# A change to a kernel

A Trainium2 kernel in Tile for eight cores. Each change is traced through the code before it is run; then its result is given, and at the end why.

## The inputs

From the reference program:

~~~python
kernel_name = 'mk_perceiver_d1_seqx_r4_2c4d3d'
~~~

The reference program's inputs, by name, type and shape, before any split over the cores:

~~~text
x: bfloat16 [32, 64, 256]
ctx_1024: bfloat16 [32, 1601, 256]
fside_1x16xSxS2_0: bfloat16 [1, 16, 64, 1601]
L0_xattn_wq: bfloat16 [256, 16, 16]
L0_xattn_bq: bfloat16 [16, 16]
L0_xattn_wk: bfloat16 [256, 16, 16]
L0_xattn_bk: bfloat16 [16, 16]
L0_xattn_wv: bfloat16 [256, 16, 16]
L0_xattn_bv: bfloat16 [16, 16]
L0_xattn_wo: bfloat16 [16, 16, 256]
L0_xattn_bo: bfloat16 [256]
L0_attn_Wq: bfloat16 [256, 2048]
L0_attn_Wk: bfloat16 [256, 256]
L0_attn_Wv: bfloat16 [256, 256]
L0_attn_Wg: bfloat16 [256, 96]
L0_attn_Wo: bfloat16 [2048, 256]
L0_ffn_W_router: bfloat16 [256, 8]
L0_ffn_b_router: bfloat16 [8]
L0_ffn_W1: bfloat16 [8, 256, 1024]
L0_ffn_b1: bfloat16 [8, 1024]
L0_ffn_W2: bfloat16 [8, 1024, 256]
L0_ffn_b2: bfloat16 [8, 256]
~~~

## The kernel

This version passes the check below.

~~~python
import contextlib
import numpy as np
import ml_dtypes
from concourse import bass, mybir
BF = mybir.dt.bfloat16
F32 = mybir.dt.float32
ACT = mybir.ActivationFunctionType
ALU = mybir.AluOpType
AX = mybir.AxisListType
NB = 4
S = 64
D = 256
LK = 1601
NKT = 13
KEYS0 = [k * 128 for k in range(12)] + [LK - 128]
EPS = 1e-5
NRING = 5
FILL = [2900] * 15 + [3700] * 13
def input_shard_spec():
    every = ("core_a", "core_b", "hbm")
    return {"x": (every, None, None), "ctx_1024": (every, None, None)}
def _constants():
    ident = np.eye(128, dtype=np.float32)
    r = np.arange(128)
    qmask = np.stack([((r % 64) // 16 == hh) * 0.25 for hh in range(4)], 1)
    em = np.stack([((r // 16) % 2 == e) * 1.0 for e in range(2)], 1)
    tail = (r >= 128 - (LK - 1536)).astype(np.float32)[:, None]
    key, b = r % 64, r // 64
    q = np.arange(64)
    cm = np.zeros((128, 2, 64), np.float32)
    for bb in range(2):
        cm[:, bb, :] = (b[:, None] == bb) & (q[None, :] >= key[:, None])
    mean = np.stack([(b == bb) / 64.0 for bb in range(2)], 1)
    sel = np.zeros((128, 2, 2, 128), np.float32)
    for bb in range(2):
        for rr in range(2):
            sel[63 + 64 * bb, bb, rr, 64 * rr : 64 * rr + 64] = 1.0
    cols = np.concatenate([qmask, em, tail], 1).astype(np.float32)
    big = np.concatenate(
        [ident, cm.reshape(128, -1), mean, sel.reshape(128, -1)], 1
    ).astype(ml_dtypes.bfloat16)
    return cols, big
def kernel(tc, ins, outs):
    nc = tc.nc
    PE, ACTE, DVE, POOL, SP = nc.tensor, nc.scalar, nc.vector, nc.gpsimd, nc.sync
    out = outs[0]
    x_d = ins["x"].rearrange("b s d -> (b s) d")
    ctx_d = ins["ctx_1024"]
    bias_d = ins["fside_1x16xSxS2_0"].rearrange("o h q k -> (o h q) k")
    cols_np, big_np = _constants()
    cols_d = nc.inline_tensor(cols_np, name="kc_cols")
    big_d = nc.inline_tensor(big_np, name="kc_big")
    with contextlib.ExitStack() as st:
        cp = st.enter_context(tc.sbuf_pool(name="consts", bufs=1))
        wp = st.enter_context(tc.sbuf_pool(name="work", bufs=2))
        lgp = st.enter_context(tc.psum_pool(name="lgp", bufs=2))
        avp = st.enter_context(tc.psum_pool(name="avp", bufs=1))
        pp = st.enter_context(tc.psum_pool(name="pp", bufs=3))
        st.enter_context(tc.manual_schedule(engines={mybir.EngineType.PE}))
        def ppt(shape, dt=F32):
            return pp.tile(shape, dt, name="pp_t", tag="pp")
        def wide(shape, dt=F32):
            return lgp.tile(shape, dt, name="lg", tag="lg")
        def wload(name, ap, shape, eng=SP):
            t = cp.tile(shape, BF, name=name)
            eng.dma_start(out=t[:], in_=ap)
            return t
        def w2d(n):
            a = ins[n]
            return a.rearrange("d h k -> d (h k)") if len(a.shape) == 3 else a
        def tpm(n):
            return w2d(n).rearrange("(t p) m -> p t m", p=128)
        ctxT = {}
        def load_ctx(b):
            t = wp.tile([128, 2, NKT * 128], BF, name="ctxT", tag="ctxT")
            SP.dma_start_transpose(out=t[:, :, 0:1536], in_=ctx_d[b, 0:1536, :])
            SP.dma_start_transpose(out=t[:, :, 1536:1664], in_=ctx_d[b, LK - 128 : LK, :])
            ctxT[b] = t
        big = cp.tile([128, big_np.shape[1]], BF, name="big")
        x_sb = cp.tile([128, 2, D], BF, name="x_sb")
        cols = cp.tile([128, cols_np.shape[1]], F32, name="cols")
        eb = cp.tile([128, NKT, 1024], BF, name="eb", tag="eb")
        wk0 = wload("wk0", tpm("L0_xattn_wk"), [128, 2, 256], ACTE)
        ACTE.dma_start(out=x_sb[:], in_=x_d.rearrange("(h p) d -> p h d", p=128))
        load_ctx(0)
        ACTE.dma_start(out=big[:], in_=big_d[:, :])
        wq0 = wload("wq0", tpm("L0_xattn_wq"), [128, 2, 256], ACTE)
        ACTE.dma_start(out=cols[:], in_=cols_d[:, :])
        ident = big[:, 0:128]
        cmask = big[:, 128:256].rearrange("p (b q) -> p b q", b=2)
        meanc = big[:, 256:258]
        selc = big[:, 258:770].rearrange("p (b r m) -> p b r m", b=2, r=2)
        stage = cp.tile([70, 128], BF, name="stage")
        POOL.dma_start(out=stage[0:64, :], in_=ins["L0_ffn_b1"].rearrange("e (c p) -> (e c) p", p=128))
        for i, n in enumerate(("L0_xattn_bk", "L0_xattn_bq")):
            v = ins[n].rearrange("(g c h) k -> c g (h k)", g=2, c=2)
            POOL.dma_start(
                out=stage[64 + 2 * i : 66 + 2 * i, :].rearrange("c (g r) -> c g r", g=2), in_=v
            )
        POOL.dma_start(out=stage[68:70, :], in_=ins["L0_xattn_bv"].rearrange("(a h) k -> a (h k)", a=2))
        wv = wload("wv", tpm("L0_xattn_wv"), [128, 2, 256], POOL)
        def load_bias(k, n):
            k0 = KEYS0[k]
            SP.dma_start_transpose(out=eb[:, k : k + n, :], in_=bias_d[:, k0 : k0 + 128 * n])
        load_bias(0, 2)
        load_bias(2, 4)
        load_ctx(1)
        load_bias(6, 6)
        load_bias(12, 1)
        wo = wload("wo", ins["L0_xattn_wo"].rearrange("(a h) k f -> (h k) a f", a=2), [128, 2, 256])
        bo = wload("bo", ins["L0_xattn_bo"].rearrange("(o f) -> o f", o=1), [1, 256])
        load_ctx(2)
        aWk = wload("aWk", tpm("L0_attn_Wk"), [128, 2, 256])
        aWv = wload("aWv", tpm("L0_attn_Wv"), [128, 2, 256])
        aWg = wload("aWg", tpm("L0_attn_Wg"), [128, 2, 96])
        aWq = wload("aWq", tpm("L0_attn_Wq"), [128, 2, 2048])
        aWo = wload("aWo", ins["L0_attn_Wo"].rearrange("(m p) f -> p m f", p=128), [128, 16, 256])
        fWr = wload("fWr", tpm("L0_ffn_W_router"), [128, 2, 8])
        fbr = wload("fbr", ins["L0_ffn_b_router"].rearrange("(o f) -> o f", o=1), [1, 8])
        fb2 = wload("fb2", ins["L0_ffn_b2"][:, :], [8, 256])
        load_ctx(3)
        w1_v = ins["L0_ffn_W1"].rearrange("e (t p) f -> e p t f", p=128)
        w2_v = ins["L0_ffn_W2"].rearrange("e (c p) f -> e p c f", p=128)
        Wt = {}
        def load_expert(key, e):
            w1 = wp.tile([128, 2, 1024], BF, name="W1", tag="W1", bufs=NRING)
            w2 = wp.tile([128, 8, 256], BF, name="W2", tag="W2", bufs=NRING)
            SP.dma_start(out=w1[:], in_=w1_v[e])
            SP.dma_start(out=w2[:], in_=w2_v[e])
            Wt[key] = (w1, w2)
        for e in range(NRING):
            load_expert((0, e), e)
        ones = cp.tile([128, 128], BF, name="ones")
        DVE.memset(ones[:], 1.0)
        epsc = cp.tile([128, 2], F32, name="epsc")
        DVE.memset(epsc[:, 0:1], EPS)
        DVE.memset(epsc[:, 1:2], -0.5)
        wk = cp.tile([128, 2, 2, 128], BF, name="wk")
        wq = cp.tile([128, 2, 2, 128], BF, name="wq")
        for dst, src in ((wk, wk0), (wq, wq0)):
            for t in range(2):
                DVE.tensor_copy(
                    dst[:, t].rearrange("p c (g r) -> p c g r", g=2),
                    src[:, t].rearrange("p (g c r) -> p c g r", g=2, c=2))
        bcol = cp.tile([128, 70], F32, name="bcol")
        b1c = lambda e, c: bcol[:, e * 8 + c : e * 8 + c + 1]
        bkc = lambda c: bcol[:, 64 + c : 65 + c]
        bqc = lambda c: bcol[:, 66 + c : 67 + c]
        bvc = lambda c: bcol[:, 68 + c : 69 + c]
        tailm = cols[:, 6:7]
        def layernorm(xt, name):
            stt = wp.tile([128, 6], F32, name=name + "s", tag="ln_s")
            mv = wp.tile([128, 2], F32, name=name + "m", tag="ln_m")
            DVE.bn_stats(stt[:], xt)
            DVE.bn_aggr(mv[:], stt[:])
            ln = wp.tile([128, 2], F32, name=name + "l", tag="ln_l")
            POOL.tensor_tensor(ln[:, 0:1], mv[:, 1:2], epsc[:, 0:1], ALU.add)
            POOL.tensor_tensor(ln[:, 1:2], ln[:, 0:1], epsc[:, 1:2], ALU.pow)
            return mv[:, 0:1], ln[:, 1:2]
        def to_T(xn, name):
            tp = ppt([128, 2, 128], BF)
            for t in range(2):
                PE.transpose(tp[:, t, :], xn[:, 128 * t : 128 * t + 128], ident)
            r = wp.tile([128, 2, 128], BF, name=name, tag="xnT")
            DVE.tensor_copy(r[:], tp[:])
            return r
        Qb = cp.tile([128, 2, 4, 4, 64], BF, name="Qb")
        def queries(h):
            mean, rstd = layernorm(x_sb[:, h, :], "ln1")
            xn = wp.tile([128, D], BF, name="xn1", tag="xn")
            DVE.tensor_scalar(xn[:], x_sb[:, h, :], mean, rstd, ALU.subtract, ALU.mult)
            xnT = to_T(xn, "xn1T")
            for c in range(2):
                qp = ppt([128, 128])
                for t in range(2):
                    PE.matmul(qp[:], lhsT=wq[:, t, c], rhs=xnT[:, t, :], start=t == 0, stop=t == 1)
                for hh in range(4):
                    DVE.tensor_scalar(
                        Qb[:, c, 2 * h : 2 * h + 2, hh, :],
                        qp[:].rearrange("p (b q) -> p b q", b=2),
                        bqc(c), cols[:, hh : hh + 1], ALU.add, ALU.mult,
                    )
        def exp_bias(k):
            ACTE.activation(eb[:, k, :], eb[:, k, :], ACT.Exp)
            if k == NKT - 1:
                DVE.tensor_scalar(eb[:, k, :], eb[:, k, :], tailm, None, ALU.mult)
        ctxo = cp.tile([128, 2, 2, NB, 64], BF, name="ctxo")
        KTs, Vs = {}, {}
        def project(b):
            cT = ctxT[b]
            KT = wp.tile([128, 2, NKT * 128], BF, name="KT", tag="KT", bufs=3)
            V = wp.tile([128, NKT, 256], BF, name="V", tag="V", bufs=3)
            KTs[b], Vs[b] = KT, V
            for n0 in range(0, NKT * 128, 512):
                n = min(512, NKT * 128 - n0)
                for c in range(2):
                    kp = ppt([128, 512])
                    for t in range(2):
                        PE.matmul(
                            kp[:, :n], lhsT=wk[:, t, c], rhs=cT[:, t, n0 : n0 + n],
                            start=t == 0, stop=t == 1,
                        )
                    DVE.tensor_scalar(KT[:, c, n0 : n0 + n], kp[:, :n], bkc(c), None, ALU.add)
                    yield 2 * n
                for k in range(n0 // 128, (n0 + n) // 128, 2):
                    m = min(2, NKT - k)
                    vp = ppt([128, 2, 256])
                    for j in range(m):
                        for t in range(2):
                            PE.matmul(
                                vp[:, j, :], lhsT=cT[:, t, (k + j) * 128 : (k + j + 1) * 128],
                                rhs=wv[:, t, :], start=t == 0, stop=t == 1,
                            )
                    if (k // 2) % 2:
                        ACTE.activation(V[:, k : k + m, :], vp[:, :m, :], ACT.Copy)
                    else:
                        DVE.tensor_copy(V[:, k : k + m, :], vp[:, :m, :])
                    yield 512 * m
        def logits(b, k):
            KT = KTs[b]
            lg = wide([128, 2, 512])
            for c in range(2):
                for g in range(2):
                    PE.matmul(
                        lg[:, g, 256 * c : 256 * c + 256],
                        lhsT=KT[64 * g : 64 * g + 64, c, k * 128 : k * 128 + 128],
                        rhs=Qb[64 * g : 64 * g + 64, c, b, :, :],
                        start=True, stop=True,
                    )
            E_t = wp.tile([128, 1024], BF, name="E_t", tag="E", bufs=4)
            ACTE.activation(E_t[:], lg[:].rearrange("p a n -> p (a n)"), ACT.Exp)
            eng = POOL if k % 4 == 2 else DVE
            eng.tensor_tensor(E_t[:], E_t[:], eb[:, k, :], ALU.mult)
            return E_t
        avs = {}
        def weighted(b, k, E_t):
            V = Vs[b]
            P_t = E_t[:].rearrange("p (a i n) -> p a i n", a=2, i=4)
            if k == 0:
                avs[b] = avp.tile([128, 2, 2, 2, 64], F32, name="av", tag="av")
            av = avs[b]
            for a in range(2):
                for i in range(4):
                    PE.matmul(
                        av[32 * i : 32 * i + 32, 0, a],
                        lhsT=V[:, k, (4 * a + i) * 32 : (4 * a + i) * 32 + 32],
                        rhs=P_t[:, a, i, :],
                        start=(k == 0 and a == 0), stop=k == NKT - 1, skip_group_check=True,
                    )
            for i in range(4):
                PE.matmul(
                    av[32 * i : 32 * i + 32, 1],
                    lhsT=ones[:, 0:32], rhs=P_t[:, :, i, :],
                    start=False, stop=k == NKT - 1, skip_group_check=True,
                )
            if k < NKT - 1:
                return
            rs = wp.tile([128, 2, 2, 64], F32, name="rs", tag="rs", bufs=1)
            DVE.reciprocal(rs[:], av[:, 1])
            tt = wp.tile([128, 2, 2, 64], F32, name="tt", tag="tt", bufs=1)
            DVE.tensor_tensor(tt[:], av[:, 0], rs[:], ALU.mult)
            for a in range(2):
                u = wp.tile([128, 64], F32, name="u", tag="u")
                DVE.tensor_scalar(u[:], tt[:, a, 1, :], cols[:, 5:6], bvc(a), ALU.mult, ALU.add)
                DVE.scalar_tensor_tensor(
                    u[:], tt[:, a, 0, :], cols[:, 4:5], u[:], ALU.mult, ALU.add
                )
                DVE.tensor_copy(ctxo[:, 0, a, b, :], u[:])
                DVE.tensor_tensor(ctxo[:, 1, a, b, :], u[:], ctxo[:, 0, a, b, :], ALU.subtract)
        x1 = cp.tile([128, 2, D], F32, name="x1")
        x2 = cp.tile([128, 2, D], F32, name="x2")
        def attn(h, big_psum):
            alloc = wide if big_psum else ppt
            U = 2 if big_psum else 1
            op = ppt([128, 256])
            for a in range(2):
                for j in range(2):
                    PE.matmul(
                        op[:], lhsT=ctxo[:, j, a, 2 * h : 2 * h + 2, :].rearrange("p b q -> p (b q)"),
                        rhs=wo[:, a, :], start=a == 0 and j == 0, stop=False,
                    )
            PE.matmul(op[:], lhsT=ones[0:1, :], rhs=bo[:], start=False, stop=True)
            DVE.tensor_tensor(x1[:, h, :], op[:], x_sb[:, h, :], ALU.add)
            mean, rstd = layernorm(x1[:, h, :], "ln2")
            xn = wp.tile([128, D], BF, name="xn2", tag="xn")
            DVE.tensor_scalar(xn[:], x1[:, h, :], mean, rstd, ALU.subtract, ALU.mult)
            yield 1280
            xT = to_T(xn, "xn2T")
            yield 256
            kp = ppt([128, 4, 128])
            for v in range(4):
                for t in range(2):
                    for r in range(2):
                        PE.matmul(kp[64 * r : 64 * r + 64, v, :], lhsT=aWk[:, t, 64 * v : 64 * v + 64],
                                  rhs=xT[:, t, :], start=t == 0, stop=t == 1)
            kT = wp.tile([128, 4, 128], BF, name="akT", tag="akT")
            DVE.tensor_copy(kT[:], kp[:])
            yield 1024
            vp = ppt([128, 512])
            for t in range(2):
                PE.matmul(vp[:, 0:256], lhsT=xT[:, t, :], rhs=aWv[:, t, :], start=t == 0, stop=t == 1)
            for t in range(2):
                PE.matmul(vp[:, 256:352], lhsT=xT[:, t, :], rhs=aWg[:, t, :], start=t == 0, stop=t == 1)
            Vx = wp.tile([128, 4, 65], BF, name="aVx", tag="aVx")
            DVE.memset(Vx[:, :, 64:65], 1.0)
            DVE.tensor_copy(Vx[:, :, 0:64], vp[:, 0:256].rearrange("p (v d) -> p v d", v=4))
            ez = wp.tile([128, 96], F32, name="ez", tag="ez")
            ACTE.activation(ez[:], vp[:, 256:352], ACT.Exp, scale=-1.0)
            DVE.tensor_scalar(ez[:], ez[:], 1.0, None, ALU.add)
            gt = wp.tile([128, 96], F32, name="gt", tag="gt")
            DVE.reciprocal(gt[:], ez[:])
            g3 = gt[:].rearrange("p (h j) -> p h j", j=3)
            gs = wp.tile([128, 32], F32, name="gs", tag="gs")
            DVE.tensor_tensor(gs[:], g3[:, :, 1], g3[:, :, 2], ALU.add)
            gc = wp.tile([128, 16, 2], BF, name="gc", tag="gc")
            DVE.tensor_copy(gc[:].rearrange("p m r -> p (m r)"), g3[:, :, 0])
            yield 700
            qT = wp.tile([128, 16, 128], BF, name="aqT", tag="aqT", bufs=1)
            for m0 in range(0, 16, 4 * U):
                qp = alloc([128, 4 * U, 128])
                for i in range(4 * U):
                    for t in range(2):
                        PE.matmul(qp[:, i, :], lhsT=aWq[:, t, 128 * (m0 + i) : 128 * (m0 + i) + 128],
                                  rhs=xT[:, t, :], start=t == 0, stop=t == 1)
                for j in range(U):
                    s_ = slice(m0 + 4 * j, m0 + 4 * j + 4)
                    if (m0 // 4 + j) % 2:
                        ACTE.activation(qT[:, s_, :], qp[:, 4 * j : 4 * j + 4], ACT.Copy, scale=0.125)
                    else:
                        DVE.tensor_scalar(qT[:, s_, :], qp[:, 4 * j : 4 * j + 4], 0.125, None, ALU.mult)
                yield 1024 * U
            pT = wp.tile([128, 4, 8, 2, 64], BF, name="apT", tag="apT", bufs=1)
            def scores(sc, c, r):
                for v in (2 * c, 2 * c + 1):
                    for b in range(2):
                        PE.matmul(
                            sc[64 * b : 64 * b + 64, 256 * (v % 2) : 256 * (v % 2) + 256],
                            lhsT=kT[64 * r : 64 * r + 64, v, 64 * b : 64 * b + 64],
                            rhs=qT[64 * r : 64 * r + 64, 4 * v : 4 * v + 4, 64 * b : 64 * b + 64],
                            start=True, stop=True,
                        )
            for c in range(2):
                for r0 in range(0, 2, U):
                    sc = alloc([128, U, 512])
                    for r in range(U):
                        scores(sc[:, r], c, r0 + r)
                    es = wp.tile([128, 8 * U, 64], BF, name="es", tag="es", bufs=1)
                    ACTE.activation(es[:].rearrange("p i q -> p (i q)"),
                                    sc[:].rearrange("p u n -> p (u n)"), ACT.Exp)
                    for b in range(2):
                        DVE.tensor_tensor(
                            pT[:, 2 * c + r0 : 2 * c + r0 + U, :, b, :],
                            es[:].rearrange("p (u i) q -> p u i q", u=U),
                            cmask[:, b, :].unsqueeze(1).unsqueeze(1).to_broadcast([128, U, 8, 64]),
                            ALU.mult)
                    yield 600 * U
            on = wp.tile([128, 32, 64], BF, name="aon", tag="aon", bufs=1)
            n0 = 0
            while n0 < 32:
                ap = alloc([128, U, 512])
                m_all = min(7 * U, 32 - n0)
                for j in range(m_all):
                    v, i, r = (n0 + j) // 8, (n0 + j) % 8 // 2, (n0 + j) % 2
                    PE.matmul(
                        ap[:, j // 7, 65 * (j % 7) : 65 * (j % 7) + 65],
                        lhsT=pT[:, v // 2 * 2 + r, 4 * (v % 2) + i].rearrange("p b q -> p (b q)"),
                        rhs=Vx[:, v, :], start=True, stop=True)
                for u in range(U):
                    m = min(7, 32 - n0 - 7 * u)
                    if m <= 0:
                        continue
                    av_ = ap[:, u, 0 : 65 * m].rearrange("p (j d) -> p j d", d=65)
                    f = wp.tile([128, 7], F32, name="af", tag="af")
                    DVE.reciprocal(f[:, :m], av_[:, :, 64])
                    DVE.tensor_tensor(f[:, :m], f[:, :m], gs[:, n0 + 7 * u : n0 + 7 * u + m], ALU.mult)
                    DVE.tensor_tensor(
                        on[:, n0 + 7 * u : n0 + 7 * u + m, :], av_[:, :, 0:64],
                        f[:, :m].unsqueeze(2).to_broadcast([128, m, 64]), ALU.mult)
                n0 += 7 * U
                yield 460 * U
            cp_ = ppt([128, 64])
            vmp = cp_[:, 0:8].rearrange("p (v b) -> p v b", v=4)
            for v in range(4):
                for r in range(2):
                    PE.matmul(vmp[64 * r : 64 * r + 64, v, :], lhsT=Vx[:, v, 0:64], rhs=meanc,
                              start=True, stop=True)
            gcp = cp_[:, 16:48].rearrange("p (b m) -> p b m", b=2)
            for b in range(2):
                for r in range(2):
                    PE.matmul(gcp[:, b], lhsT=selc[:, b, r, :], rhs=gc[:, :, r],
                              start=r == 0, stop=r == 1)
            vm = wp.tile([128, 4, 2], F32, name="vm", tag="vm")
            DVE.tensor_copy(vm[:], vmp)
            cv = wp.tile([128, 16, 2], F32, name="cv", tag="cv")
            for b in range(2):
                DVE.tensor_tensor(cv[:, :, b].rearrange("p (v i) -> p v i", v=4),
                                  gcp[:, b].rearrange("p (v i) -> p v i", v=4),
                                  vm[:, :, b : b + 1].to_broadcast([128, 4, 4]), ALU.mult)
            yield 600
            oT = wp.tile([128, 16, 128], BF, name="aoT", tag="aoT", bufs=1)
            for n0 in (0, 8):
                tp = alloc([128, 8, 128], BF)
                for j in range(8):
                    n = 2 * (n0 + j)
                    PE.transpose(tp[:, j, :], on[:, n : n + 2, :].rearrange("p a d -> p (a d)"), ident)
                if n0:
                    ACTE.activation(oT[:, n0 : n0 + 8, :], tp[:, 0:8], ACT.Copy)
                else:
                    DVE.tensor_copy(oT[:, n0 : n0 + 8, :], tp[:, 0:8])
                oe = oT[:, n0 : n0 + 8, :].rearrange("p n (b q) -> p n b q", b=2)[:, :, :, 63]
                DVE.tensor_tensor(oe, oe, cv[:, n0 : n0 + 8, :], ALU.add)
                yield 1024
            op = ppt([128, 256])
            for n0 in (0, 8):
                for n in range(n0, n0 + 8):
                    PE.matmul(op[:], lhsT=oT[:, n, :], rhs=aWo[:, n, :],
                              start=n == 0, stop=n == 15)
                yield 2048
            DVE.tensor_tensor(x2[:, h, :], op[:], x1[:, h, :], ALU.add)
        fin = cp.tile([128, 2, D], BF, name="fin")
        def ffn(h, big_psum, experts):
            alloc = wide if big_psum else ppt
            U = 2 if big_psum else 1
            mean, rstd = layernorm(x2[:, h, :], "ln3")
            xn = wp.tile([128, D], F32, name="xn3", tag="xn3", bufs=1)
            DVE.tensor_scalar(xn[:], x2[:, h, :], mean, rstd, ALU.subtract, ALU.mult)
            xh = wp.tile([128, D], BF, name="xn3h", tag="xn")
            DVE.tensor_copy(xh[:], xn[:])
            xl = wp.tile([128, D], BF, name="xn3l", tag="xnl", bufs=1)
            DVE.tensor_tensor(xl[:], xn[:], xh[:], ALU.subtract)
            yield 0
            xT = to_T(xh, "xn3T")
            xTl = to_T(xl, "xn3Tl")
            yield 512
            rp = ppt([128, 8])
            for j, xx in enumerate((xT, xTl)):
                for t in range(2):
                    PE.matmul(rp[:], lhsT=xx[:, t, :], rhs=fWr[:, t, :], start=t == 0 and j == 0, stop=False)
            PE.matmul(rp[:], lhsT=ones[0:1, :], rhs=fbr[:], start=False, stop=True)
            lgt = wp.tile([128, 8], F32, name="lgt", tag="lgt")
            DVE.tensor_copy(lgt[:], rp[:])
            top = wp.tile([128, 8], F32, name="top", tag="top")
            DVE.max(top[:], lgt[:])
            dl = wp.tile([128, 8], F32, name="dl", tag="dl")
            DVE.tensor_scalar(dl[:], lgt[:], top[:, 0:1], None, ALU.subtract)
            ex = wp.tile([128, 8], F32, name="ex", tag="ex")
            ACTE.activation(ex[:], dl[:], ACT.Exp)
            wm = wp.tile([128, 8], F32, name="wm", tag="wm")
            ws = wp.tile([128, 1], F32, name="ws", tag="ws")
            DVE.scalar_tensor_tensor(wm[:], lgt[:], top[:, 1:2], ex[:], ALU.is_ge, ALU.mult,
                                     accum_out=ws[:])
            wr = wp.tile([128, 1], F32, name="wr", tag="wr")
            DVE.reciprocal(wr[:], ws[:])
            DVE.tensor_scalar(wm[:], wm[:], wr[:], None, ALU.mult)
            wb = wp.tile([128, 8], BF, name="wb", tag="wb")
            DVE.tensor_copy(wb[:], wm[:])
            state = {"acc": x2[:, h, :]}
            def accumulate(yp, scal, last):
                if last:
                    dst = fin[:, h, :]
                else:
                    t = wp.tile([128, D], F32, name="acc", tag="acc")
                    dst = t[:]
                if scal is None:
                    DVE.tensor_tensor(dst, yp[:], state["acc"], ALU.add)
                else:
                    DVE.scalar_tensor_tensor(dst, yp[:], scal, state["acc"], ALU.mult, ALU.add)
                state["acc"] = dst
            def second(e, hT, last):
                w2 = Wt[(h, e)][1]
                yp = ppt([128, 256])
                for c in range(8):
                    PE.matmul(yp[:], lhsT=hT[:, c, :], rhs=w2[:, c, :], start=c == 0, stop=c == 7)
                accumulate(yp, wm[:, e : e + 1], last)
            prev = None
            for n, e in enumerate(experts):
                w1 = Wt[(h, e)][0]
                hT = wp.tile([128, 8, 128], BF, name="hT", tag="hT")
                for c0 in range(0, 8, 4 * U):
                    hp = alloc([128, 4 * U, 128])
                    for c in range(4 * U):
                        for t in range(2):
                            PE.matmul(
                                hp[:, c, :], lhsT=w1[:, t, (c0 + c) * 128 : (c0 + c + 1) * 128],
                                rhs=xT[:, t, :], start=t == 0, stop=t == 1)
                    for c in range(4 * U):
                        if c % 2:
                            ACTE.activation(hT[:, c0 + c, :], hp[:, c, :], ACT.Relu, bias=b1c(e, c0 + c))
                        else:
                            DVE.tensor_scalar(hT[:, c0 + c, :], hp[:, c, :], b1c(e, c0 + c), 0.0,
                                              ALU.add, ALU.max)
                    yield 1024 * U
                if n == 1:
                    wtp = ppt([8, 128], BF)
                    PE.transpose(wtp[:], wb[:], ident)
                    wT = wp.tile([8, 128], BF, name="wT", tag="wT")
                    DVE.tensor_copy(wT[:], wtp[:])
                if n == 2:
                    b2p = ppt([128, 256])
                    PE.matmul(b2p[:], lhsT=wT[:], rhs=fb2[:], start=True, stop=True)
                    accumulate(b2p, None, False)
                if prev is not None:
                    second(*prev, False)
                    yield 2048
                prev = (e, hT)
                nxt = NEXT_LOAD.get((h, n))
                if nxt is not None:
                    load_expert(*nxt)
            second(*prev, True)
            yield 2048
        def drain(g):
            for _ in g:
                pass
        def pull(g, cols_):
            got = 0
            while g is not None and got < cols_:
                n = next(g, None)
                if n is None:
                    return False
                got += n
            return True
        def constants():
            stp = ppt([128, 70], BF)
            PE.transpose(stp[:], stage[:], ident[0:70, 0:70])
            DVE.tensor_copy(bcol[:], stp[:])
        constants()
        queries(0)
        p0 = project(0)
        pull(p0, 2048)
        queries(1)
        NEXT_LOAD = {}
        for n in range(8):
            nx = n + NRING - 1
            if n >= 1 and nx < 8:
                NEXT_LOAD[(0, n)] = ((0, nx), nx)
        order1 = [(i + 8 - NRING) % 8 for i in range(8)]
        def chain(*gs):
            for g in gs:
                yield from g()
        fill_a = chain(lambda: project(1), lambda: project(2), lambda: project(3))
        fill_b = chain(lambda: attn(0, False), lambda: ffn(0, False, list(range(8))))
        steps = []
        for b in range(NB):
            for k0 in range(0, NKT, 2):
                steps.append((b, list(range(k0, min(NKT, k0 + 2)))))
        for k in range(2):
            exp_bias(k)
        drain(p0)
        pend = None
        for s_, (b, ks) in enumerate(steps):
            Es = [(b, k, logits(b, k)) for k in ks]
            if b == 0:
                for k in ks:
                    if k + 2 < NKT:
                        exp_bias(k + 2)
            if pend:
                for p in pend:
                    weighted(*p)
            pend = Es
            if s_ == 15:
                drain(fill_a)
            pull(fill_a if s_ < 15 else fill_b, FILL[s_])
        for p in pend:
            weighted(*p)
        drain(fill_b)
        for e in range(8):
            Wt[(1, e)] = Wt[(0, e)]
        drain(attn(1, True))
        for n in range(8 - NRING):
            NEXT_LOAD[(1, n + 1)] = ((1, n), n)
        drain(ffn(1, True, order1))
        every = cp.tile([128, 8, 2 * D], BF, name="every", tag="eb")
        with tc.collective(replica_groups=[list(range(8))], shared_outs=[every[:]], sems=1) as cc:
            (recv,) = cc.sems
            inc = cc.remote_dma_broadcast_einops(
                every[:], fin[:].rearrange("p h d -> p (h d)"), remote_sem=recv, repeat="R p f -> S p R f")
            cc.wait_inc(recv, inc, acquire=[every[:]])
        out_v = out.rearrange("b s d -> (b s) d").rearrange("(r h p) d -> p r h d", r=8, h=2)
        for h in range(2):
            SP.dma_start(out=out_v[:, :, h, :], in_=every[:].rearrange("p r (h d) -> p r h d", h=2)[:, :, h, :])
~~~

## The check

Each version is built for the chip and then run in the instruction-level simulator with its race detector on. The run must end, and the outputs must be finite and agree with the reference within bounds. A version can fail by a data race, a semaphore race, a deadlock, NaN or inf, wrong values, a read of memory that it has not written, or a refusal by the build. The simulator fills memory that was never written with NaN and refuses most reads of bytes that still belong to an earlier tile. Tile gives a tile its slot at its first write; tiles of one tag take their slots in the order in which the code first writes them, while other ready work may be reordered; a deadlock over slots is found when the kernel is built.

## Change 1, to the kernel above

~~~diff
--- before.py
+++ after.py
@@ -15,7 +15,7 @@
 KEYS0 = [k * 128 for k in range(12)] + [LK - 128]
 EPS = 1e-5
 NRING = 5
-FILL = [2900] * 15 + [3700] * 13
+FILL = [4000] * 7 + [2800] * 21
 def input_shard_spec():
     every = ("core_a", "core_b", "hbm")
     return {"x": (every, None, None), "ctx_1024": (every, None, None)}
@@ -56,7 +56,7 @@
         lgp = st.enter_context(tc.psum_pool(name="lgp", bufs=2))
         avp = st.enter_context(tc.psum_pool(name="avp", bufs=1))
         pp = st.enter_context(tc.psum_pool(name="pp", bufs=3))
-        st.enter_context(tc.manual_schedule(engines={mybir.EngineType.PE}))
+        st.enter_context(tc.manual_schedule(engines={mybir.EngineType.PE, mybir.EngineType.Activation, mybir.EngineType.DVE}))
         def ppt(shape, dt=F32):
             return pp.tile(shape, dt, name="pp_t", tag="pp")
         def wide(shape, dt=F32):
@@ -80,31 +80,35 @@
         x_sb = cp.tile([128, 2, D], BF, name="x_sb")
         cols = cp.tile([128, cols_np.shape[1]], F32, name="cols")
         eb = cp.tile([128, NKT, 1024], BF, name="eb", tag="eb")
+        ACTE.dma_start(out=x_sb[:], in_=x_d.rearrange("(h p) d -> p h d", p=128))
         wk0 = wload("wk0", tpm("L0_xattn_wk"), [128, 2, 256], ACTE)
-        ACTE.dma_start(out=x_sb[:], in_=x_d.rearrange("(h p) d -> p h d", p=128))
-        load_ctx(0)
-        ACTE.dma_start(out=big[:], in_=big_d[:, :])
+        ACTE.dma_start(out=big[:, 0:128], in_=big_d[:, 0:128])
         wq0 = wload("wq0", tpm("L0_xattn_wq"), [128, 2, 256], ACTE)
-        ACTE.dma_start(out=cols[:], in_=cols_d[:, :])
+        wv = wload("wv", tpm("L0_xattn_wv"), [128, 2, 256], POOL)
+        ctxT[0] = wp.tile([128, 2, NKT * 128], BF, name="ctxT", tag="ctxT")
+        SP.dma_start_transpose(out=ctxT[0][:, :, 0:512], in_=ctx_d[0, 0:512, :])
         ident = big[:, 0:128]
         cmask = big[:, 128:256].rearrange("p (b q) -> p b q", b=2)
         meanc = big[:, 256:258]
         selc = big[:, 258:770].rearrange("p (b r m) -> p b r m", b=2, r=2)
         stage = cp.tile([70, 128], BF, name="stage")
-        POOL.dma_start(out=stage[0:64, :], in_=ins["L0_ffn_b1"].rearrange("e (c p) -> (e c) p", p=128))
         for i, n in enumerate(("L0_xattn_bk", "L0_xattn_bq")):
             v = ins[n].rearrange("(g c h) k -> c g (h k)", g=2, c=2)
             POOL.dma_start(
                 out=stage[64 + 2 * i : 66 + 2 * i, :].rearrange("c (g r) -> c g r", g=2), in_=v
             )
         POOL.dma_start(out=stage[68:70, :], in_=ins["L0_xattn_bv"].rearrange("(a h) k -> a (h k)", a=2))
-        wv = wload("wv", tpm("L0_xattn_wv"), [128, 2, 256], POOL)
+        POOL.dma_start(out=stage[0:64, :], in_=ins["L0_ffn_b1"].rearrange("e (c p) -> (e c) p", p=128))
+        POOL.dma_start(out=cols[:], in_=cols_d[:, :])
         def load_bias(k, n):
             k0 = KEYS0[k]
             SP.dma_start_transpose(out=eb[:, k : k + n, :], in_=bias_d[:, k0 : k0 + 128 * n])
         load_bias(0, 2)
+        SP.dma_start_transpose(out=ctxT[0][:, :, 512:1536], in_=ctx_d[0, 512:1536, :])
+        SP.dma_start_transpose(out=ctxT[0][:, :, 1536:1664], in_=ctx_d[0, LK - 128 : LK, :])
         load_bias(2, 4)
         load_ctx(1)
+        SP.dma_start(out=big[:, 128:], in_=big_d[:, 128:])
         load_bias(6, 6)
         load_bias(12, 1)
         wo = wload("wo", ins["L0_xattn_wo"].rearrange("(a h) k f -> (h k) a f", a=2), [128, 2, 256])
@@ -185,12 +189,13 @@
             if k == NKT - 1:
                 DVE.tensor_scalar(eb[:, k, :], eb[:, k, :], tailm, None, ALU.mult)
         ctxo = cp.tile([128, 2, 2, NB, 64], BF, name="ctxo")
-        KTs, Vs = {}, {}
+        KTs, Vs, projected = {}, {}, {}
         def project(b):
             cT = ctxT[b]
             KT = wp.tile([128, 2, NKT * 128], BF, name="KT", tag="KT", bufs=3)
             V = wp.tile([128, NKT, 256], BF, name="V", tag="V", bufs=3)
             KTs[b], Vs[b] = KT, V
+            projected[b] = 0
             for n0 in range(0, NKT * 128, 512):
                 n = min(512, NKT * 128 - n0)
                 for c in range(2):
@@ -211,10 +216,11 @@
                                 vp[:, j, :], lhsT=cT[:, t, (k + j) * 128 : (k + j + 1) * 128],
                                 rhs=wv[:, t, :], start=t == 0, stop=t == 1,
                             )
-                    if (k // 2) % 2:
+                    if b and (k // 2) % 2:
                         ACTE.activation(V[:, k : k + m, :], vp[:, :m, :], ACT.Copy)
                     else:
                         DVE.tensor_copy(V[:, k : k + m, :], vp[:, :m, :])
+                    projected[b] = k + m
                     yield 512 * m
         def logits(b, k):
             KT = KTs[b]
@@ -229,9 +235,10 @@
                     )
             E_t = wp.tile([128, 1024], BF, name="E_t", tag="E", bufs=4)
             ACTE.activation(E_t[:], lg[:].rearrange("p a n -> p (a n)"), ACT.Exp)
-            eng = POOL if k % 4 == 2 else DVE
+            return E_t
+        def biased(b, k, E_t):
+            eng = POOL if k % 4 == 0 and k < NKT - 1 else DVE
             eng.tensor_tensor(E_t[:], E_t[:], eb[:, k, :], ALU.mult)
-            return E_t
         avs = {}
         def weighted(b, k, E_t):
             V = Vs[b]
@@ -255,18 +262,19 @@
                 )
             if k < NKT - 1:
                 return
-            rs = wp.tile([128, 2, 2, 64], F32, name="rs", tag="rs", bufs=1)
-            DVE.reciprocal(rs[:], av[:, 1])
-            tt = wp.tile([128, 2, 2, 64], F32, name="tt", tag="tt", bufs=1)
-            DVE.tensor_tensor(tt[:], av[:, 0], rs[:], ALU.mult)
+            sel = []
+            for j in (1, 0):
+                u = wp.tile([128, 2, 64], F32, name="u", tag=f"u{j}", bufs=1)
+                DVE.tensor_scalar(u[:], av[:, j, :, 1, :], cols[:, 5:6], None, ALU.mult)
+                DVE.scalar_tensor_tensor(u[:], av[:, j, :, 0, :], cols[:, 4:5], u[:], ALU.mult, ALU.add)
+                sel.append(u)
+            den, num = sel
+            DVE.reciprocal(den[:], den[:])
+            DVE.tensor_tensor(num[:], num[:], den[:], ALU.mult)
             for a in range(2):
-                u = wp.tile([128, 64], F32, name="u", tag="u")
-                DVE.tensor_scalar(u[:], tt[:, a, 1, :], cols[:, 5:6], bvc(a), ALU.mult, ALU.add)
-                DVE.scalar_tensor_tensor(
-                    u[:], tt[:, a, 0, :], cols[:, 4:5], u[:], ALU.mult, ALU.add
-                )
-                DVE.tensor_copy(ctxo[:, 0, a, b, :], u[:])
-                DVE.tensor_tensor(ctxo[:, 1, a, b, :], u[:], ctxo[:, 0, a, b, :], ALU.subtract)
+                DVE.tensor_scalar(num[:, a], num[:, a], bvc(a), None, ALU.add)
+            DVE.tensor_copy(ctxo[:, 0, :, b, :], num[:])
+            DVE.tensor_tensor(ctxo[:, 1, :, b, :], num[:], ctxo[:, 0, :, b, :], ALU.subtract)
         x1 = cp.tile([128, 2, D], F32, name="x1")
         x2 = cp.tile([128, 2, D], F32, name="x2")
         def attn(h, big_psum):
@@ -523,11 +531,6 @@
             stp = ppt([128, 70], BF)
             PE.transpose(stp[:], stage[:], ident[0:70, 0:70])
             DVE.tensor_copy(bcol[:], stp[:])
-        constants()
-        queries(0)
-        p0 = project(0)
-        pull(p0, 2048)
-        queries(1)
         NEXT_LOAD = {}
         for n in range(8):
             nx = n + NRING - 1
@@ -537,35 +540,78 @@
         def chain(*gs):
             for g in gs:
                 yield from g()
-        fill_a = chain(lambda: project(1), lambda: project(2), lambda: project(3))
-        fill_b = chain(lambda: attn(0, False), lambda: ffn(0, False, list(range(8))))
+        bulk = chain(lambda: project(0), lambda: project(1), lambda: project(2), lambda: project(3))
+        bulk2 = ffn(0, False, list(range(8)))
+        primary = None
+        live = {"bulk": True, "primary": False, "bulk2": False}
+        def fill(cols_, chunks=1):
+            got = 0
+            while got < cols_:
+                n = None
+                if chunks and live["primary"]:
+                    n = next(primary, None)
+                    chunks -= 1
+                    if n is None:
+                        live["primary"] = False
+                        live["bulk2"] = True
+                        continue
+                elif live["bulk"]:
+                    n = next(bulk, None)
+                    if n is None:
+                        live["bulk"] = False
+                        continue
+                elif live["bulk2"]:
+                    n = next(bulk2, None)
+                    if n is None:
+                        live["bulk2"] = False
+                        continue
+                else:
+                    return
+                got += n
         steps = []
         for b in range(NB):
             for k0 in range(0, NKT, 2):
                 steps.append((b, list(range(k0, min(NKT, k0 + 2)))))
+        queries(0)
+        constants()
         for k in range(2):
             exp_bias(k)
-        drain(p0)
-        pend = None
+        pend = []
         for s_, (b, ks) in enumerate(steps):
+            while projected.get(b, 0) <= ks[-1]:
+                next(bulk)
+            if s_ == 2:
+                queries(1)
             Es = [(b, k, logits(b, k)) for k in ks]
             if b == 0:
                 for k in ks:
                     if k + 2 < NKT:
                         exp_bias(k + 2)
-            if pend:
-                for p in pend:
-                    weighted(*p)
+            for p in pend:
+                weighted(*p)
+            if s_ == 14:
+                primary = attn(0, False)
+                live["primary"] = True
             pend = Es
-            if s_ == 15:
-                drain(fill_a)
-            pull(fill_a if s_ < 15 else fill_b, FILL[s_])
+            share = FILL[s_] // (len(Es) + 1)
+            for p in Es:
+                fill(share)
+                biased(*p)
+            fill(share)
         for p in pend:
             weighted(*p)
-        drain(fill_b)
+        while live["primary"]:
+            fill(1)
+        for e in range(8):
+            Wt[(1, e)] = Wt.get((0, e))
+        primary = attn(1, True)
+        live["primary"] = True
+        while live["primary"]:
+            fill(2000)
+        while live["bulk2"]:
+            fill(2000)
         for e in range(8):
             Wt[(1, e)] = Wt[(0, e)]
-        drain(attn(1, True))
         for n in range(8 - NRING):
             NEXT_LOAD[(1, n + 1)] = ((1, n), n)
         drain(ffn(1, True, order1))
~~~

### Trace

1. Hunks in order.
 - `FILL` becomes 4000 for steps 0-6 and 2800 for the other 21.
 - `manual_schedule` now covers PE, Activation and DVE.
 - Loads: x before `wk0`; `big` split at column 128; `cols` and `wv` reordered on POOL; `ctxT[0]` filled by three transposes (0:512, 512:1536, 1536:1664).
 - `project` records `projected[b]`, and `project(0)` copies V on DVE only.
 - `logits` ends at the exp; `biased` does the multiply on POOL for k = 0, 4, 8 and on DVE otherwise.
 - The `weighted` epilogue is rewritten with tags `u1` and `u0`, bufs=1.
 - The start-up calls are removed, then re-added later in another order; `fill` replaces `pull` in the main loop.
 - `attn(1)` interleaves with `ffn(0)`.

2. Loads. `big[:, 0:128]` and `big[:, 128:]` together cover every column. `ident` lies in the first part; `cmask`, `meanc` and `selc` lie in the second and are read only in `attn`, which starts at step 14. The `ctxT[0]` pieces meet at 512 and 1536, so all 1664 columns are written before `load_ctx(2)` wants a slot of that two-slot tag. All transposes remain on the SP stream, so the two-stream corruption that the Trainium skill describes in "DMA: Bandwidth & Descriptors" does not arise. `cols` is written whole by POOL before its first reader is emitted. Nothing is missing here.

3. Do the slots of `KT` and `V` (bufs=3) survive in-order engines? One `project` yields 15 chunks: twelve of 1024, then 256, 256, 512. Step 0 forces chunks 1-3 (K, K, V, so `projected[0]` = 2), then three fills of 1333 take two each, reaching 9. Step 1 ends at 16, step 2 at 22, step 3 at 29, step 4 at 35, step 5 at 41. Step 6 has share 2000: chunks 42-45 (2048 columns), then 46 and 47. Chunk 46 writes KT[3] in KT[0]'s slot. The last reader, `logits(0, 12)`, is emitted at the head of step 6, before the fills. Chunk 48 first writes V[3], in step 7, after `weighted(*p)` has emitted `weighted(0, 12)`, the last reader of V[0]. No cycle. `bulk` ends in step 10, so the `while projected...` loop never exhausts it.

4. Tag `E`, bufs=4: two pending tiles and two new ones, with `weighted` releasing the pending pair before the next step's exps. Enough. `exp_bias` covers 0 and 1 at the start and k+2 during b = 0, up to 12, each before its `biased`.

5. The epilogue. With j = 1, `u` takes column 5 times the e = 1 half of the denominator plus column 4 times the e = 0 half; j = 0 does the same for the numerator. `sel` is [den, num], as `den, num = sel` expects. The masks are 0 or 1, so the selected quotient equals the former selected product. Each DVE instruction has one PSUM tensor input, within the limit stated in the Trainium skill's "PSUM — Partial Sum Buffer". `num[:, a] + bvc(a)` keeps the bias. Legal and equal in value.

6. `attn(0)` yields 22 times and each `fill` pulls it first. Steps 14-20 make 20 fill calls, so it ends in step 21, and `ffn(0)` starts there. Can `attn(1)`'s `xnT` tile find a slot? `ffn(0)` holds `xT`, while `xTl` is released after the router, well before `attn(1)` begins. Two slots suffice. The `op` PSUM tile is held over one yield of 2048, which exceeds both 933 and 2000; the following fill pulls the same generator first, so no other `pp` tile comes between.

7. Start-up order, the removed and re-added calls. Formerly `constants()` preceded `queries(0)`. Now the lines are
 `queries(0)`
 `constants()`
 Who writes what `queries` reads? `queries` uses `bqc(c)`, which is `bcol[:, 66 + c : 67 + c]`, as the scalar of `DVE.tensor_scalar(Qb[...], qp..., bqc(c), cols[...], ALU.add, ALU.mult)`. `bcol` is made by `cp.tile([128, 70], F32, name="bcol")`, with no memset. Its only writer in the printed code is `DVE.tensor_copy(bcol[:], stp[:])`, inside `constants()`.

8. Could scheduling repair the order? For c = 0, h = 0 the first such instruction reads column 66; there are 2 × 4 = 8 such reads in `queries(0)`, all emitted before the copy. Dependencies come from the traced order, so the copy is a later write that must follow these reads. Besides, DVE is now in the manual schedule, so reader and writer stand on one in-order engine with the reader first. The DMA into `stage` fills a different tile and does not help.

9. What follows. `bcol` has no slot or data at the read, since a tile gets its slot at its first write. The value added to `qp` would be never-written memory. In the simulator that is NaN fill, which would then spread through `Qb` and the logits. `queries(1)` at step 2 and `project(0)` come after `constants()`, so only batches 0 and 1 of `Qb` are touched; that is already fatal.

10. Weighing. Slot counts, epilogue arithmetic and load coverage hold. The read of `bcol` ahead of its only write is certain on every schedule and sits at the beginning of the run. The forecast is a read of never-written memory. NaN would be its consequence, and a stuck slot request at build is a lesser possibility.

Verdict before the run: it reads memory that it has not written, or goes out of bounds (chance of passing: 3 in 100).

### Result

The version read memory that it had not written, or went out of bounds.

~~~text
concourse.bass_interp.WorkerFailure: Worker process crashed during simulation: 1 (exit code 1), 2 (exit code 1), 3 (exit code 1), 4 (exit code 1), 5 (exit code 1), 6 (exit code 1), 7 (exit code 1), 8 (exit code 1)
Worker 1 raised RuntimeError: Attempt to read data for sbuf tensor bcol_198 (id: 42) accessed memory that's uninitialized
(The other workers' errors are in this exception's `raised`, and on stderr.)
~~~

## Trying a fix

Step 7 already found this fault. The message's uninitialized sbuf tensor `bcol_198` is the tile `bcol`, which `queries(0)` reads through `bqc(c)` ahead of the copy in `constants()`. Workers 1 to 8 all stop; the printed text is worker 1's. The two calls must be exchanged.

~~~diff
--- before.py
+++ after.py
@@ -573,6 +573,6 @@
             for k0 in range(0, NKT, 2):
                 steps.append((b, list(range(k0, min(NKT, k0 + 2)))))
+        constants()
         queries(0)
-        constants()
         for k in range(2):
             exp_bias(k)
~~~

With `constants()` first, the copy into `bcol` precedes every read through `bqc`, `bkc`, `bvc` and `b1c`. It needs only `stage` and `big[:, 0:128]`, both loaded earlier, so in-order engines cannot wait in a circle there. Chunk and slot counts stay as traced. The remaining risk is a hidden fault later on, chiefly tag `xnT` with two slots: `attn(1)` must take the slot of `xTl` while `ffn(0)` still holds `xT`. A pass is likely. Chance of passing: 85 in 100.

The patched version passed the check.

The run confirms that the exchange clears the read of `bcol`, and the patched version, not run on a chip, passes whole. The patch cures the fault. It gives up the change's placing of `queries(0)` ahead of `constants()`: on the in-order PE and DVE the layer norm and its transposes now stand behind the work that waits for `stage`. The passing run also answers the forecast's doubt about tag `xnT`.

## Why change 1 failed

The rule comes from the code and the checker's stated behaviour: dependencies follow the traced order, so a later copy is a write after the reads and cannot feed them, and here the read of bytes never written is refused. Before the change, `constants()` standing ahead of `queries(0)` protected these lines.

A chip would be harmed too, by the code's order (not run): whatever bytes lay in `bcol` would be added as the query bias for batches 0 and 1.

The trace in hindsight. The forecast was right, and steps 7 and 8 decided it.

Step 1 says "`cols` and `wv` reordered on POOL"; `cols` moved there from ACTE, and only `wv` was on POOL before. Step 5 says "Each DVE instruction has one PSUM tensor input"; only the two in the loop over `j`, which read `av`, have one, and the rest of the epilogue has none, so the limit is still kept. Step 6 says "held over one yield of 2048"; the second `op` is held over two, one after each `n0` half, and its conclusion stands because each exceeds 933 and 2000. Step 9 says "`bcol` has no slot or data at the read"; the data was missing, but the program built and the read reached a named tile.

The recounts of steps 3, 6 and 8 agree: 15 chunks, 22 yields, 20 fills, 8 reads. The result settles step 10's doubt about a stuck slot request at build, and shows the read refused before any NaN spread. The pass of the patched version bears out the finding that slots, epilogue and loads hold.

To carry over. When calls that write or read tiles change order, list for each helper the tiles it reads, those behind lambdas such as `bqc` included, and check that the call writing each tile is traced before the first of those reads.
